# A change to a kernel

A Trainium2 kernel in raw Bass. Each change is traced through the code before it is run; then its result is given, and at the end why.

## The inputs

From the reference program:

~~~python
kernel_name = 'mk_prb_d1_jaxref_r8_3b4b7d'
~~~

The reference program's inputs, by name, type and shape:

~~~text
L0_attn_x: float32 [16, 512, 128]
L0_attn_Wq: float32 [128, 128]
L0_attn_bq: float32 [128]
L0_attn_Wk: float32 [128, 128]
L0_attn_bk: float32 [128]
L0_attn_Wv: float32 [128, 128]
L0_attn_bv: float32 [128]
L0_attn_Wo: float32 [128, 128]
L0_attn_bo: float32 [128]
L0_ffn_gate_w: float32 [32, 128]
L0_ffn_gate_bias: float32 [32]
L0_ffn_expert_gate: float32 [32, 64, 128]
L0_ffn_expert_up: float32 [32, 64, 128]
L0_ffn_expert_down: float32 [32, 128, 64]
L0_ffn_shared_gate: float32 [128, 128]
L0_ffn_shared_up: float32 [128, 128]
L0_ffn_shared_down: float32 [128, 128]
~~~

## The kernel

This version passes the check below. Parts that the changes do not touch are left out, as marked.

~~~python
from contextlib import ExitStack
import numpy as np
import concourse.bass as bass
from concourse import mybir
F32 = mybir.dt.float32
F32R = mybir.dt.float32r
ALU = mybir.AluOpType
ACT = mybir.ActivationFunctionType
AX = mybir.AxisListType
P = 128
B, S, D = 16, 512, 128
TILES = S // P
HEADS, DH = 16, 8
PER, GROUPS = 4, 4
E, I = 32, 64
N_GROUP, TOP_K = 4, 8
PER_GROUP = E // N_GROUP
ROUTED_SCALING = 2.5
EPS = 1e-5
WARM = 40
PAIRS = E // 2
UNITS = PAIRS + 1
NEVER = -3e38
PREP_INPUTS, PREP_LOGITS, PREP_WEIGHTS = 5, 6, 16
FINISH = 3
C_IDENT = 0
C_NEG_W = C_IDENT + P
C_NEG_Q = C_NEG_W + 1
C_NEG_K = C_NEG_Q + 1
C_NEG_AUX = C_NEG_K + 1
C_RANK = C_NEG_AUX + 1
C_POW = C_RANK + TILES * N_GROUP
C_MASK_Q = C_POW + TILES
C_MASK_K = C_MASK_Q + P
C_AUX = C_MASK_K + P
C_END = C_AUX + S
def rows_of(x_rows, b):
    return x_rows[:, bass.ds((b + 1) * TILES, TILES), :]
def expert_phase(nc, t, dram):
    with ExitStack() as ctx:
        def sb(name, shape, dt=F32):
            return ctx.enter_context(nc.sbuf_tensor(name, shape, dt))
        def psum(name, shape):
            return ctx.enter_context(nc.psum_tensor(name, shape, F32))
        def sem(name):
            return ctx.enter_context(nc.semaphore(name))
        x_rows, xt_hi, xt_lo, const = t["x_rows"], t["xt_hi"], t["xt_lo"], t["const"]
        ident = const[:, C_IDENT:C_IDENT + P]
        WIDE = PAIRS * P
        later = x_rows[:, 4 * TILES:(B + 2) * TILES, :].rearrange("p n d -> p (n d)")
        wg_raw, wu_raw, wd_raw = [later[:, n * (WIDE + P):(n + 1) * (WIDE + P)] for n in range(3)]
        wg_hi, wg_lo = sb("wg_hi", [P, WIDE + P], F32R), sb("wg_lo", [P, WIDE + P], F32R)
        wu_hi, wu_lo = sb("wu_hi", [P, WIDE + P], F32R), sb("wu_lo", [P, WIDE + P], F32R)
        wd_hi, wd_lo = sb("wd_hi", [P, WIDE + P], F32R), sb("wd_lo", [P, WIDE + P], F32R)
        gate_w = sb("gate_w", [P, E])
        gate_b = sb("gate_b", [P, TILES, E])
# ... lines 57 to 67 left out
        TG = TILES * N_GROUP
# ... lines 69 to 94 left out
        up_ps = [psum(f"up_ps{n}", [P, S]) for n in range(2)]
        spread_ps = [psum(f"spread_ps{n}", [P, S]) for n in range(2)]
        ffn_ps = psum("ffn_ps", [P, S])
        prep_ps = psum("prep_ps", [P, S])
        x_in = [sem("x_in0"), sem("x_in1")]
        const_in = sem("const_in")
        small_in = sem("small_in")
        pick_in = sem("pick_in")
        wg_in, wu_in, wd_in = sem("wg_in"), sem("wu_in"), sem("wd_in")
        zeroed = sem("zeroed")
        w_rounded = sem("w_rounded")
        w_split = sem("w_split")
        picked = sem("picked")
        has_var, has_rstd, has_xn = sem("has_var"), sem("has_rstd"), sem("has_xn")
        has_xt = sem("has_xt")
        has_w_row = sem("has_w_row")
        has_wt_round = sem("has_wt_round")
        step = sem("step")
        prep_full, prep_free = sem("prep_full"), sem("prep_free")
        gate_full, gate_free = sem("gate_full"), sem("gate_free")
        up_full, up_free = sem("up_full"), sem("up_free")
        spread_full, spread_free = sem("spread_full"), sem("spread_free")
        ffn_free = sem("ffn_free")
        hi_full, hi_used = sem("hi_full"), sem("hi_used")
        lo_full, lo_used = sem("lo_full"), sem("lo_used")
        PREP_USES, PREP_EARLY = 4, 3
        block = ctx.enter_context(nc.Block())
        @block.sync
        def _(sp):
            sp.dma_start(rows_of(x_rows, 0), dram["x"][:, 0:TILES, :]).then_inc(x_in[0], 16)
            sp.dma_start(const[:, :], dram["const"]).then_inc(const_in, 16)
            sp.dma_start(gate_w[:, :], dram["gate_w"]).then_inc(small_in, 16)
            sp.dma_start(gate_b[:, :, :], dram["gate_b"]).then_inc(small_in, 16)
            sp.dma_start(bo[:, :], dram["bo"]).then_inc(small_in, 16)
            sp.dma_start(wg_raw, dram["wg"]).then_inc(wg_in, 16)
            sp.dma_start(wu_raw, dram["wu"]).then_inc(wu_in, 16)
            sp.dma_start(wd_raw, dram["wd"]).then_inc(wd_in, 16)
            sp.dma_start(rows_of(x_rows, 1), dram["x"][:, TILES:2 * TILES, :]).then_inc(x_in[1], 16)
            for n in range(4):
                sp.dma_start(pick_raw[n][0:2 * E, :], dram["pick"][:, n * S:(n + 1) * S]).then_inc(pick_in, 16)
            sp.wait_ge(w_split, 3)
            with sp.Fori(1, B // 2) as it:
                for half in range(2):
                    sp.wait_ge(x_in[half], it * 16)
                    b = it * 2 + half
                    sp.dma_start(rows_of(x_rows, b), dram["x"][:, bass.ds(b * TILES, TILES), :]).then_inc(x_in[half], 16)
            sp.wait_ge(x_in[0], B // 2 * 16)
            sp.dma_start(rows_of(x_rows, B), dram["x"][:, 0:TILES, :]).then_inc(x_in[0], 16)
        @block.gpsimd
        def _(pool):
            for d in range(3):
                pool.memset(beats[d][:, :, :], 0.0).then_inc(zeroed, 1)
            for n in range(2):
                pool.memset(weighted[n][:, :], 0.0).then_inc(zeroed, 1)
                pool.memset(w_hi[n][:, :].bitcast(F32), 0.0).then_inc(zeroed, 1)
                pool.memset(w_lo[n][:, :].bitcast(F32), 0.0).then_inc(zeroed, 1)
            pool.memset(x_rows[:, 0:TILES, :], 0.0).then_inc(zeroed, 1)
            pool.wait_ge(const_in, 16)
            def inverse_deviation(count):
                pool.wait_ge(has_var, count)
                pool.tensor_tensor(rstd[:, :], var_eps[:, :], const[:, C_POW:C_POW + TILES], ALU.pow).then_inc(has_rstd, 1)
            inverse_deviation(1)
            pool.wait_ge(w_rounded, 2)
            pool.tensor_tensor(wu_lo[:, :], wu_raw, wu_hi[:, :].bitcast(F32), ALU.subtract).then_inc(w_split, 1)
            pool.wait_ge(w_rounded, 3)
            pool.tensor_tensor(wd_lo[:, :], wd_raw, wd_hi[:, :].bitcast(F32), ALU.subtract).then_inc(w_split, 1)
            with pool.Fori(0, B // 2) as it:
                for half in range(2):
                    for u in range(UNITS):
                        k = half * UNITS + u
                        done = it * (2 * UNITS) + k
                        pool.wait_ge(hi_full, done + 3)
                        pool.wait_ge(lo_used, done + 2)
                        pool.tensor_tensor(w_lo[k % 2][:, :], weighted[k % 2][:, :], w_hi[k % 2][:, :].bitcast(F32), ALU.subtract).then_inc(lo_full, 1)
                        if u == 0:
                            inverse_deviation(it * 2 + half + 2)
        @block.scalar
        def _(act):
# ... lines 173 to 176 left out
            def copy_inputs(n, splits):
                if splits is not None:
                    act.wait_ge(has_xt, splits)
                act.wait_ge(prep_full, n)
                act.copy(xt_raw[:, :], prep_ps[:, :]).then_inc(prep_free, 1)
            def gate_tanh(n):
                act.wait_ge(prep_full, n)
                act.activation(th[:, :, :].rearrange("p t e -> p (t e)"), prep_ps[:, 0:TILES * E], ACT.Tanh, scale=0.5).then_inc(prep_free, 1)
            def round_weights(n):
                act.wait_ge(prep_full, n)
                act.copy(wt_round[:, :], prep_ps[0:2 * E, :]).then_inc(has_wt_round, 1)
            copy_inputs(1, None)
            gate_tanh(2)
            act.wait_ge(wg_in, 16)
            act.copy(wg_hi[:, :], wg_raw).then_inc(w_rounded, 1)
            act.wait_ge(wu_in, 16)
            act.copy(wu_hi[:, :], wu_raw).then_inc(w_rounded, 1)
            act.wait_ge(small_in, 48)
            act.wait_ge(pick_in, 64)
            for n in range(4):
                act.copy(pick[:, 4 * n:4 * n + 4, :].rearrange("p a b -> p (a b)"), pick_raw[n][0:2 * E, :]).then_inc(picked, 1)
            act.wait_ge(wd_in, 16)
            act.copy(wd_hi[:, :], wd_raw).then_inc(w_rounded, 1)
            round_weights(3)
            act.wait_ge(picked, 4)
            def round_weighted(done, b, u, slot):
                if u == 1:
                    act.wait_ge(up_free, done + 2)
                elif u == 0:
                    act.wait_ge(spread_free, b * PAIRS + 2)
                else:
                    act.wait_ge(spread_free, b * PAIRS + u + 1)
                act.wait_ge(hi_used, done + 1)
                act.wait_ge(lo_full, done + 1)
                act.copy(w_hi[slot][:, :], weighted[slot][:, :]).then_inc(hi_full, 1)
            def finish_ffn(b):
                act.wait_ge(lo_used, (b + 1) * UNITS + 3)
                act.wait_ge(prep_free, (b + 1) * PREP_USES + 1)
                act.activation(ffn_t[:, :], ffn_ps[:, :], ACT.Identity, bias=bo[:, 0:1]).then_inc(ffn_free, 1)
            with act.Fori(0, B // 2) as it:
                for half in range(2):
                    b = it * 2 + half
                    uses = b * PREP_USES + PREP_EARLY
                    for u in range(UNITS):
                        k = half * UNITS + u
                        done = it * (2 * UNITS) + k
                        if u == 2:
                            finish_ffn(b - 1)
                        act.wait_ge(gate_full, done + 1)
                        act.wait_ge(up_free, done + 1)
                        act.activation(silu[k % 2][:, :], gate_ps[k % 2][:, :], ACT.Silu).then_inc(gate_free, 1)
                        round_weighted(done, b, u, (k + 1) % 2)
                        if u == PREP_INPUTS:
                            copy_inputs(uses + 2, b + 1)
                        if u == PREP_LOGITS:
                            gate_tanh(uses + 3)
                        if u == PREP_WEIGHTS:
                            round_weights(uses + 4)
            round_weighted(B * UNITS, B, 0, (B * UNITS + 1) % 2)
            finish_ffn(B - 1)
        @block.vector
        def _(dve):
            V = nc.vector
# ... lines 240 to 243 left out
            def then(instruction):
                instruction.then_inc(step, 1)
                count[1] += 1
                dve.wait_ge(step, count[0] + count[1])
            def variance(b):
                rows = rows_of(x_rows, b)
                for i in range(TILES):
                    last = V.bn_stats(stats[:, i, :], rows[:, i, :])
                then(last)
                V.memset(spare[:, :], 0.0)
                for i in range(TILES):
                    last = V.bn_aggr(mean_var[:, i, :], stats[:, i, :])
                then(last)
                V.tensor_scalar(var_eps[:, :], mean_var[:, :, 1], EPS, None, ALU.add).then_inc(has_var, 1)
            def normalise(b, n):
                rows = rows_of(x_rows, b)
                dve.wait_ge(has_rstd, n)
                for i in range(TILES):
                    last = V.tensor_scalar(xn[:, i, :], rows[:, i, :], mean_var[:, i, 0:1], rstd[:, i:i + 1], ALU.subtract, ALU.mult)
                last.then_inc(has_xn, 1)
            def split_inputs(b, n):
                dve.wait_ge(prep_free, n)
                at = bass.ds(b * S, S)
                then(V.tensor_copy(xt_hi[:, at], xt_raw[:, :]))
                V.tensor_tensor(xt_lo[:, at], xt_raw[:, :], xt_hi[:, at].bitcast(F32), ALU.subtract).then_inc(has_xt, 1)
            def grp(a):
                return a[:, :, :].rearrange("p t (g e) -> p (t g) e", g=N_GROUP)
            def score_experts(n):
                dve.wait_ge(prep_free, n)
                then(V.tensor_scalar(scores[:, :, :], th[:, :, :], 0.5, 0.5, ALU.mult, ALU.add))
                then(V.tensor_tensor(choice[:, :, :], scores[:, :, :], gate_b[:, :, :], ALU.add))
            def pair_off():
                c = grp(choice)
                V.tensor_tensor(hi1[:, :, :], c[:, :, 0:4], c[:, :, 4:8], ALU.max)
                then(V.tensor_tensor(lo1[:, :, :], c[:, :, 0:4], c[:, :, 4:8], ALU.min))
                V.tensor_tensor(hi2[:, :, :], hi1[:, :, 0:2], hi1[:, :, 2:4], ALU.max)
                V.tensor_tensor(lo2a[:, :, :], hi1[:, :, 0:2], hi1[:, :, 2:4], ALU.min)
                then(V.tensor_tensor(lo2b[:, :, :], lo1[:, :, 0:2], lo1[:, :, 2:4], ALU.max))
                then(V.tensor_tensor(lo2[:, :, :], lo2a[:, :, :], lo2b[:, :, :], ALU.max))
            def group_scores():
                V.tensor_tensor(hi3[:, :], hi2[:, :, 0], hi2[:, :, 1], ALU.max)
                V.tensor_tensor(lo3a[:, :], hi2[:, :, 0], hi2[:, :, 1], ALU.min)
                then(V.tensor_tensor(lo3b[:, :], lo2[:, :, 0], lo2[:, :, 1], ALU.max))
                then(V.tensor_tensor(lo3[:, :], lo3a[:, :], lo3b[:, :], ALU.max))
                then(V.tensor_tensor(group_score[:, :, :].rearrange("p t g -> p (t g)"), hi3[:, :], lo3[:, :], ALU.add))
            def choose_groups():
                g = group_score
                for d in (1, 2, 3):
                    last = V.tensor_tensor(beats[d - 1][:, :, d:N_GROUP], g[:, :, 0:N_GROUP - d], g[:, :, d:N_GROUP], ALU.is_ge)
                then(last)
                for d in (1, 2, 3):
                    last = V.tensor_tensor(net[d - 1][:, :, :], beats[d - 1][:, :, d:N_GROUP + d], beats[d - 1][:, :, 0:N_GROUP], ALU.subtract)
                then(last)
                then(V.tensor_tensor(net[0][:, :, :], net[0][:, :, :], net[1][:, :, :], ALU.add))
                then(V.tensor_tensor(net[0][:, :, :], net[0][:, :, :], net[2][:, :, :], ALU.add))
            def mask_groups():
                rank = const[:, C_RANK:C_RANK + TG].rearrange("p (t g) -> p t g", t=TILES)
                then(V.tensor_tensor(group_on[:, :, :], net[0][:, :, :], rank, ALU.is_ge))
                on = group_on[:, :, :].rearrange("p t g -> p (t g)").unsqueeze(2).to_broadcast([P, TG, PER_GROUP])
                then(V.tensor_tensor(grp(masked), grp(choice), on, ALU.mult))
                then(V.tensor_scalar(masked[:, :, :], masked[:, :, :], 0.0, None, ALU.add))
            def choose_experts():
                for i in range(TILES):
                    last = V.max(top8[:, i, :], masked[:, i, :])
                then(last)
            def mark_experts():
                V.memset(spare[:, :], 0.0)
                for i in range(TILES):
                    last = V.match_replace(taken[:, i, :], top8[:, i, :], masked[:, i, :], NEVER)
                then(last)
                then(V.tensor_tensor(chosen[:, :, :], taken[:, :, :], masked[:, :, :], ALU.not_equal))
                then(V.tensor_tensor(chosen[:, :, :], chosen[:, :, :], scores[:, :, :], ALU.mult))
            def weigh_experts():
                then(V.tensor_reduce(w_sum[:, :], chosen[:, :, :], AX.X, ALU.add))
                then(V.tensor_scalar(w_sum[:, :], w_sum[:, :], 1e-20, None, ALU.add))
                then(V.reciprocal(w_sum[:, :], w_sum[:, :]))
                then(V.tensor_scalar(w_sum[:, :], w_sum[:, :], ROUTED_SCALING, None, ALU.mult))
                over = w_sum[:, :].unsqueeze(2).to_broadcast([P, TILES, E])
                for n in range(2):
                    last = V.tensor_tensor(w_row[:, :, n, :], chosen[:, :, :], over, ALU.mult)
                last.then_inc(has_w_row, 1)
            def split_weights(n):
                dve.wait_ge(has_wt_round, n)
                V.scalar_tensor_tensor(wt[:, :], wt_round[:, :].bitcast(F32), const[0:2 * E, C_NEG_W:C_NEG_W + 1],
                                       prep_ps[0:2 * E, :], ALU.mult, ALU.add).then_inc(prep_free, 1)
            def add_output(b):
                dve.wait_ge(prep_full, (b + 1) * PREP_USES + PREP_EARLY + 1)
                rows = rows_of(x_rows, b)
                V.tensor_tensor(rows, prep_ps[:, :].rearrange("p (t d) -> p t d", t=TILES), rows, ALU.add).then_inc(prep_free, 1)
            dve.wait_ge(const_in, 16)
            dve.wait_ge(zeroed, 10)
            dve.wait_ge(x_in[0], 16)
            variance(0)
# ... lines 337 to 342 left out
            steps_each = count[1]
            dve.wait_ge(w_rounded, 1)
            V.tensor_tensor(wg_lo[:, :], wg_raw, wg_hi[:, :].bitcast(F32), ALU.subtract).then_inc(w_split, 1)
            split_weights(1)
            with dve.Fori(0, B // 2) as it:
                for half in range(2):
# ... lines 349 to 351 left out
                    count[1] = 0
                    for u in range(UNITS):
                        k = half * UNITS + u
                        done = it * (2 * UNITS) + k
                        dve.wait_ge(up_full, done + 1)
                        dve.wait_ge(gate_free, done + 3)
                        if u == 0:
                            dve.wait_ge(lo_full, done + 2)
                            V.tensor_tensor(weighted[k % 2][:, :], up_ps[k % 2][:, :], silu[k % 2][:, :], ALU.mult).then_inc(up_free, 1)
                        else:
                            V.tensor_tensor(hidden[k % 2][:, :], up_ps[k % 2][:, :], silu[k % 2][:, :], ALU.mult).then_inc(up_free, 1)
                            pair = b * PAIRS + u - 1
                            dve.wait_ge(up_free, done + 3)
                            dve.wait_ge(spread_full, pair + 1)
                            dve.wait_ge(lo_full, done + 2)
                            V.tensor_tensor(weighted[k % 2][:, :], spread_ps[(u - 1) % 2][:, :], hidden[k % 2][:, :], ALU.mult).then_inc(spread_free, 1)
                        if u == FINISH:
# ... lines 369 to 396 left out
        def _(pe):
            def transpose_inputs(n, use):
                pe.wait_ge(has_xn, n)
                pe.wait_ge(prep_free, use + 1)
                for i in range(TILES):
                    last = pe.transpose(prep_ps[:, i * P:(i + 1) * P], xn[:, i, :], ident)
                last.then_inc(prep_full, 1)
            def route(use):
                pe.wait_ge(prep_free, use + 1)
                for i in range(TILES):
                    last = pe.matmul(prep_ps[:, i * E:(i + 1) * E], xt_raw[:, i * P:(i + 1) * P], gate_w[:, :], start=True, stop=True)
                last.then_inc(prep_full, 1)
            def transpose_weights(n, use):
                pe.wait_ge(has_w_row, n)
                pe.wait_ge(prep_free, use + 1)
                for i in range(TILES):
                    last = pe.matmul(prep_ps[0:2 * E, i * P:(i + 1) * P], w_row[:, i, :, :].rearrange("p a e -> p (a e)"), ident, start=True, stop=True)
                last.then_inc(prep_full, 1)
            def transpose_output(b):
                pe.wait_ge(ffn_free, b + 2)
                pe.wait_ge(prep_free, (b + 1) * PREP_USES + PREP_EARLY + 1)
                for i in range(TILES):
                    last = pe.transpose(prep_ps[:, i * P:(i + 1) * P], ffn_t[:, i * P:(i + 1) * P], ident)
                last.then_inc(prep_full, 1)
            def project(out, hi, lo, u, x_hi, x_lo):
                at = slice(u * P, (u + 1) * P)
                pe.matmul(out[:, :], hi[:, at], x_hi, start=True, stop=False)
                pe.matmul(out[:, :], hi[:, at], x_lo, start=False, stop=False)
                return pe.matmul(out[:, :], lo[:, at], x_hi, start=False, stop=True)
            def down_hi(done, b, u, slot):
                if u == 0:
                    pe.wait_ge(ffn_free, b + 1)
                pe.wait_ge(hi_full, done + 1)
                at = slice(u * P, (u + 1) * P)
                pe.matmul(ffn_ps[:, :], wd_hi[:, at], w_hi[slot][:, :], start=u == 0, stop=False)
                pe.matmul(ffn_ps[:, :], wd_lo[:, at], w_hi[slot][:, :], start=False, stop=False).then_inc(hi_used, 1)
            def down_lo(done, u, slot):
                pe.wait_ge(lo_full, done + 1)
                pe.matmul(ffn_ps[:, :], wd_hi[:, u * P:(u + 1) * P], w_lo[slot][:, :], start=False, stop=u == UNITS - 1).then_inc(lo_used, 1)
            pe.wait_ge(const_in, 16)
            transpose_inputs(1, 0)
            pe.wait_ge(small_in, 48)
            route(1)
            transpose_weights(1, 2)
            pe.wait_ge(w_split, 3)
            pe.wait_ge(picked, 4)
            pe.wait_ge(zeroed, 10)
            pe.matmul(ffn_ps[:, :], wd_hi[:, 0:P], w_hi[0][:, :], start=True, stop=False)
            with pe.Fori(0, B // 2) as it:
                for half in range(2):
                    b = it * 2 + half
                    uses = b * PREP_USES + PREP_EARLY
                    x_hi, x_lo = xt_hi[:, bass.ds(b * S, S)], xt_lo[:, bass.ds(b * S, S)]
                    pe.wait_ge(has_xt, b + 1)
                    for u in range(UNITS):
                        k = half * UNITS + u
                        done = it * (2 * UNITS) + k
                        down_lo(done, (u - 3) % UNITS, (k + 1) % 2)
                        pe.wait_ge(gate_free, done + 1)
                        project(gate_ps[k % 2], wg_hi, wg_lo, u, x_hi, x_lo).then_inc(gate_full, 1)
                        if u == FINISH:
                            transpose_output(b - 1)
                        pe.wait_ge(up_free, done + 1)
                        project(up_ps[k % 2], wu_hi, wu_lo, u, x_hi, x_lo).then_inc(up_full, 1)
                        if u:
                            pair = b * PAIRS + u - 1
                            if u == 1:
                                pe.wait_ge(prep_free, uses + 1)
                            pe.wait_ge(spread_free, pair + 1)
                            pe.matmul(spread_ps[(u - 1) % 2][:, :], pick[:, u - 1, :], wt[:, :], start=True, stop=True).then_inc(spread_full, 1)
                        down_hi(done, b, (u - 2) % UNITS, k % 2)
                        if u == PREP_INPUTS:
                            transpose_inputs(b + 2, uses + 1)
# ... lines 470 to 473 left out
            for n in range(3):
                down_lo(B * UNITS + n, UNITS - 3 + n, (n + 1) % 2)
                if n < 2:
                    down_hi(B * UNITS + n, B - 1, UNITS - 2 + n, n)
            transpose_output(B - 1)
def attention_phase(nc, t, dram):
    with ExitStack() as ctx:
        def sb(name, shape, dt=F32):
            return ctx.enter_context(nc.sbuf_tensor(name, shape, dt))
        def psum(name, shape):
            return ctx.enter_context(nc.psum_tensor(name, shape, F32))
        def sem(name):
            return ctx.enter_context(nc.semaphore(name))
        x_rows, xt_hi, xt_lo, const = t["x_rows"], t["xt_hi"], t["xt_lo"], t["const"]
        ident = const[:, C_IDENT:C_IDENT + P]
        GW = GROUPS * P
        weights = sb("weights", [P, 2 * PER, S])
        wq_raw, wk_raw, wv_raw = weights[:, 0, :], weights[:, 1, :], weights[:, 2, 0:D]
        aux_raw, aux_const = weights[0:3, 4:6, :], weights[0:3, 6:8, :]
        wq = [sb("wq_hi", [D, GW], F32R), sb("wq_lo", [D, GW], F32R)]
        wk = [sb("wk_hi", [D, GW], F32R), sb("wk_lo", [D, GW], F32R)]
        aux = sb("aux", [3, 2, GW], F32R)
        aux_rows = sb("aux_rows", [3, S], F32R)
        masks = sb("masks", [P, 2, P], F32R)
        ident_r = sb("ident_r", [P, P], F32R)
        wv = [sb("wv_hi", [D, D], F32R), sb("wv_lo", [D, D], F32R)]
        wo, bv = sb("wo", [D, D]), sb("bv", [P, D])
        x_seq = [sb("x_seq_hi", [D, S], F32R), sb("x_seq_lo", [D, S], F32R)]
        rounded = sb("rounded", [P, S], F32R)
        q_rows = [sb(f"q_rows{g}", [P, S], F32R) for g in range(2)]
        qm_rows = [sb(f"qm_rows{g}", [P, S], F32R) for g in range(2)]
        k_rows = [sb(f"k_rows{g}", [P, S], F32R) for g in range(2)]
        k_apart = [sb(f"k_apart{g}", [P, PER, S], F32R) for g in range(GROUPS)]
        neg_max = [sb(f"neg_max{n}", [P, TILES, PER]) for n in range(2)]
# ... lines 508 to 518 left out
        weights_in = sem("weights_in")
        zeroed = sem("zeroed")
        weights_scaled, aux_summed, aux_rounded = sem("weights_scaled"), sem("aux_summed"), sem("aux_rounded")
        weights_rounded, weights_split = sem("weights_rounded"), sem("weights_split")
        ones_set = sem("ones_set")
        seq_in = sem("seq_in")
        misc_full, misc_free = sem("misc_full"), sem("misc_free")
# ... lines 526 to 534 left out
        MISC_EARLY, MISC_GROUP, MISC_SEQ = 6, 3, 3 * GROUPS + 1
        MAXIMA = [(3, (0, 1)), (3, (2, 3)), (2, (0, 1)), (2, (2, 3)), (1, (0, 1, 2, 3)), (0, (0, 1, 2, 3))]
        SCORES = [(0, (j,)) for j in range(PER)] + [(1, (j,)) for j in range(PER)] + [(2, (0, 1)), (2, (2, 3)), (3, (0, 1, 2, 3))]
        NM, NS = len(MAXIMA), len(SCORES)
        scored = [4, 8, 10, 11]
        block = ctx.enter_context(nc.Block())
        @block.sync
        def _(sp):
            for dst, name in ((aux_raw, "aux_bias"), (aux_const, "aux_const"), (wk_raw, "wk"), (wq_raw, "wq"), (wv_raw, "wv"),
                              (wo[:, :], "wo"), (bv[:, :], "bv")):
                sp.dma_start(dst, dram[name]).then_inc(weights_in, 16)
            def load_sequence(b):
                for dst, src in zip(x_seq, (xt_hi, xt_lo)):
                    sp.dma_start(dst[:, :].bitcast(F32), src[:, bass.ds(b * S, S)].bitcast(F32)).then_inc(seq_in, 16)
            load_sequence(0)
            with sp.Fori(0, B) as b:
                sp.wait_ge(misc_full, b * MISC_SEQ + MISC_EARLY + MISC_GROUP + 2)
                load_sequence(b + 1)
                sp.wait_ge(result_full, b + 2)
                sp.dma_start(dram["out"][:, bass.ds(b * TILES, TILES), :], result[:, :, :]).then_inc(result_out, 16)
            sp.wait_ge(result_out, (B + 2) * 16)
            sp.wait_ge(seq_in, (B + 1) * 32)
        @block.gpsimd
        def _(pool):
            pool.memset(max_cols[:, :, :].bitcast(F32), 0.0).then_inc(zeroed, 1)
            pool.memset(values[:, :, :, :], 0.0).then_inc(zeroed, 1)
            pool.memset(heads_out[:, :, :], 0.0).then_inc(zeroed, 1)
            pool.memset(sums_t[:, :], 1.0).then_inc(zeroed, 1)
            pool.wait_ge(zeroed, 4)
            pool.memset(values[:, :, :, DH:DH + 1], 1.0).then_inc(ones_set, 1)
            for g in range(GROUPS):
                pool.memset(k_apart[g][:, :, :].bitcast(F32), 0.0).then_inc(zeroed, 1)
        @block.scalar
        def _(act):
            act.sem_inc(score_free, 2)
            act.sem_inc(sums_moved, 1)
            act.wait_ge(weights_in, 7 * 16)
            act.mul(wq_raw, wq_raw, DH ** -0.5).then_inc(weights_scaled, 1)
            act.copy(ident_r[:, :], ident)
            act.copy(masks[:, :, :].rearrange("p a b -> p (a b)"), const[:, C_MASK_Q:C_MASK_Q + 2 * P])
            act.copy(aux_rows[:, :], const[0:3, C_AUX:C_AUX + S])
            act.copy(wk[0][:, :], wk_raw)
            act.copy(wv[0][:, :], wv_raw)
            act.wait_ge(weights_scaled, 1)
            act.copy(wq[0][:, :], wq_raw).then_inc(weights_rounded, 1)
            act.wait_ge(aux_summed, 1)
            act.copy(aux[:, :, :], aux_const).then_inc(aux_rounded, 1)
            def round_projection(misc):
                act.wait_ge(misc_full, misc + 1)
                act.copy(rounded[:, :], misc_ps[:, :]).then_inc(qk_rounded, 1)
            def set_apart(g, split):
                act.wait_ge(misc_free, split)
                for j in (2, 3):
                    rows = slice(32 * j, 32 * j + 32)
                    last = act.copy(k_apart[g][rows, j, :], k_rows[g % 2][rows, :].bitcast(F32))
                last.then_inc(last_apart, 1)
            def move_heads(b):
                act.wait_ge(heads_turned, b + 1)
                act.copy(heads_out_t[:, :], sums_ps[:, :]).then_inc(heads_moved, 1)
            act.wait_ge(zeroed, 8)
            for n in range(4):
                round_projection(n)
                if n % 2:
                    set_apart(n // 2, n + 1)
            with act.Fori(0, B) as b:
                misc0 = b * MISC_SEQ + MISC_EARLY
                for g in range(GROUPS):
                    n = b * GROUPS + g
                    misc = misc0 + g * MISC_GROUP
                    for i, (kb, heads) in enumerate(SCORES):
# ... lines 605 to 615 left out
                        if i == (5 if g else 6):
                            set_apart((g + 2) % GROUPS, misc + 2)
                        if i == 8:
                            round_projection(misc + 1)
                    act.wait_ge(weights_free, (n + 1) * TILES + 2)
                    act.copy(sums_t[:, :], sums_ps[:, :]).then_inc(sums_moved, 1)
            move_heads(B)
        @block.vector
        def _(dve):
            V = nc.vector
            dve.sem_inc(misc_free, 1)
            dve.sem_inc(max_free, 2)
            dve.sem_inc(result_out, 32)
            dve.wait_ge(weights_in, 7 * 16)
            V.scalar_tensor_tensor(aux_const[:, 0, :], aux_raw[:, 0, :], DH ** -0.5, aux_const[:, 0, :], ALU.mult, ALU.add)
            V.tensor_tensor(aux_const[:, 1, :], aux_raw[:, 1, :], aux_const[:, 1, :], ALU.add).then_inc(aux_summed, 1)
            dve.wait_ge(weights_rounded, 1)
            for raw, (hi, lo) in ((wq_raw, wq), (wk_raw, wk), (wv_raw, wv)):
                V.tensor_tensor(lo[:, :], raw, hi[:, :].bitcast(F32), ALU.subtract)
            dve.wait_ge(aux_summed, 1)
            dve.wait_ge(aux_rounded, 1)
            V.scalar_tensor_tensor(aux[:, :, :], aux[:, :, :].bitcast(F32), const[0:3, C_NEG_AUX:C_NEG_AUX + 1],
                                   aux_const, ALU.mult, ALU.add).then_inc(weights_split, 1)
            def split_projection(out, neg, n):
                dve.wait_ge(qk_rounded, n + 1)
                V.scalar_tensor_tensor(out[:, :], rounded[:, :].bitcast(F32), const[:, neg:neg + 1],
                                       misc_ps[:, :], ALU.mult, ALU.add).then_inc(misc_free, 1)
            def maximum(g, n, i):
                qb, heads = MAXIMA[i]
                dve.wait_ge(max_full, n * NM + i + 1)
                keys = (qb + 1) * P
                if len(heads) == 2:
                    rows = max_ps[i % 2][:, :, 0:keys]
                else:
                    rows = max_ps[i % 2][:, :, :].rearrange("p a s -> p (a s)")[:, 0:PER * keys].rearrange("p (h k) -> p h k", k=keys)
                V.tensor_reduce(neg_max[g % 2][:, qb, heads[0]:heads[-1] + 1], rows, AX.X, ALU.max, negate=True).then_inc(max_free, 1)
            def split_maxima(g, n):
                cols = max_cols[:, :, :].rearrange("p t (h r) -> p t h r", r=32)
                dve.wait_ge(max_free, (n + 1) * NM + 2)
                V.tensor_copy(cols[:, :, :, 28], neg_max[g % 2][:, :, :]).then_inc(max_high, 1)
                dve.wait_ge(max_high, n + 1)
                V.tensor_tensor(cols[:, :, :, 29], neg_max[g % 2][:, :, :], cols[:, :, :, 28].bitcast(F32), ALU.subtract).then_inc(max_split, 1)
            def move_values(misc):
                dve.wait_ge(misc_full, misc + 1)
                bias = bv[:, :].rearrange("p (h d) -> p h d", d=DH).unsqueeze(1).to_broadcast([P, TILES, HEADS, DH])
                V.tensor_tensor(values[:, :, :, 0:DH], misc_ps[:, :].rearrange("p (t h d) -> p t h d", t=TILES, d=DH), bias, ALU.add).then_inc(misc_free, 1)
            def add_maxima(g, misc):
                dve.wait_ge(misc_full, misc + 1)
                V.tensor_tensor(qm_rows[g % 2][:, :], misc_ps[:, :], q_rows[g % 2][:, :].bitcast(F32), ALU.add).then_inc(misc_free, 1)
            def set_apart(g, split):
                dve.wait_ge(misc_free, split)
                for j in (0, 1):
                    rows = slice(32 * j, 32 * j + 32)
                    last = V.tensor_copy(k_apart[g][rows, j, :], k_rows[g % 2][rows, :].bitcast(F32))
                last.then_inc(first_apart, 1)
            def divide(g, n):
                dve.wait_ge(sums_turned, n + 1)
                turned = sums_ps[:, :].rearrange("p (t h r) -> p t h r", t=TILES, r=32)
                V.reciprocal(divisor[:, :, :], turned[:, :, :, DH]).then_inc(has_divisor, 1)
                dve.wait_ge(has_divisor, n + 1)
                out = heads_out[:, :, g * 32:(g + 1) * 32].rearrange("p t (h d) -> p t h d", d=DH)
                V.tensor_tensor(out, turned[:, :, :, 0:DH], divisor[:, :, :].unsqueeze(3).to_broadcast([P, TILES, PER, DH]), ALU.mult).then_inc(divided, 1)
            def add_up(b):
                dve.wait_ge(projected, b + 1)
                dve.wait_ge(result_out, (b + 1) * 16)
                V.tensor_tensor(result[:, :, :], sums_ps[:, :].rearrange("p (t d) -> p t d", t=TILES),
                                rows_of(x_rows, b - 1), ALU.add).then_inc(result_full, 1)
            dve.wait_ge(zeroed, 8)
            for n in range(4):
                split_projection((k_rows, q_rows)[n % 2][n // 2], (C_NEG_K, C_NEG_Q)[n % 2], n)
                if n % 2 == 0:
                    set_apart(n // 2, n + 2)
            for i in range(NM):
                maximum(0, 0, i)
            split_maxima(0, 0)
            add_maxima(0, 4)
            maximum(1, 1, 0)
            maximum(1, 1, 1)
            dve.wait_ge(ones_set, 1)
            move_values(5)
            with dve.Fori(0, B) as b:
                misc0 = b * MISC_SEQ + MISC_EARLY
                for g in range(GROUPS):
                    n = b * GROUPS + g
                    misc = misc0 + g * MISC_GROUP
                    new = g % 2
                    divide((g + 3) % GROUPS, n)
                    maximum(g + 1, n + 1, 2)
                    if g == 0:
                        maximum(g + 1, n + 1, 3)
                    dve.wait_ge(first_apart, n + 1)
                    dve.wait_ge(last_apart, n + 1)
                    split_projection(k_rows[new], C_NEG_K, n * 2 + 4)
                    if g == 0:
                        add_up(b)
                    else:
                        maximum(g + 1, n + 1, 3)
                    set_apart((g + 2) % GROUPS, misc + 2)
                    maximum(g + 1, n + 1, 4)
                    split_projection(q_rows[new], C_NEG_Q, n * 2 + 5)
                    maximum(g + 1, n + 1, 5)
                    split_maxima(g + 1, n + 1)
                    add_maxima((g + 1) % GROUPS, misc + 2)
                    maximum(g + 2, n + 2, 0)
                    maximum(g + 2, n + 2, 1)
                move_values(misc0 + GROUPS * MISC_GROUP)
            divide(GROUPS - 1, B * GROUPS)
            add_up(B)
        @block.tensor
        def _(pe):
            pe.sem_inc(weights_free, 2)
            def turn_sums(n):
                pe.wait_ge(sums_moved, n + 1)
                for i in range(TILES):
                    last = pe.transpose(sums_ps[:, i * P:(i + 1) * P], sums_t[:, i * P:(i + 1) * P], ident)
                last.then_inc(sums_turned, 1)
            def scores(g, n, i):
                kb, heads = SCORES[i]
                pe.wait_ge(score_free, n * NS + i + 1)
                cols = S - kb * P
                out = score_ps[i % 2][:, 0:len(heads) * cols].rearrange("p (h c) -> p h c", c=cols)
                for h, head in enumerate(heads):
                    pe.matmul(out[:, h, :], k_apart[g][:, head, kb * P:(kb + 1) * P], qm_rows[g % 2][:, kb * P:], start=h == 0, stop=False)
                pe.matmul(out[:, :, 0:P], ident_r[:, :], masks[:, 1, :].unsqueeze(1).to_broadcast([P, len(heads), P]), start=False, stop=True).then_inc(score_full, 1)
            def turn_heads(b):
                pe.wait_ge(divided, b * GROUPS + 1)
                for i in range(TILES):
                    last = pe.transpose(sums_ps[:, i * P:(i + 1) * P], heads_out[:, i, :], ident)
                last.then_inc(heads_turned, 1)
            def project_output(b):
                pe.wait_ge(heads_moved, b + 1)
                for i in range(TILES):
                    at = slice(i * P, (i + 1) * P)
                    last = pe.matmul(sums_ps[:, at], heads_out_t[:, at], wo[:, :], start=True, stop=True)
                last.then_inc(projected, 1)
            def three_passes(out, lhs, rhs, stop=False):
                pe.matmul(out, lhs[0], rhs[0], start=True, stop=False)
                pe.matmul(out, lhs[0], rhs[1], start=False, stop=False)
                return pe.matmul(out, lhs[1], rhs[0], start=False, stop=stop)
            def project(w, which, g, misc):
                at = slice(g * P, (g + 1) * P)
                pe.wait_ge(misc_free, misc + 1)
                three_passes(misc_ps[:, :], [w[0][:, at], w[1][:, at]], [x_seq[0][:, :], x_seq[1][:, :]])
                pe.matmul(misc_ps[:, :], aux[:, which, at], aux_rows[:, :], start=False, stop=True).then_inc(misc_full, 1)
            def maxima(g, n, i):
                qb, heads = MAXIMA[i]
                pe.wait_ge(max_free, n * NM + i + 1)
                keys = (qb + 1) * P
                each = S // keys
                for a in range(len(heads) // each):
                    out = max_ps[i % 2][:, a, 0:each * keys].rearrange("p (h k) -> p h k", k=keys)
                    for h in range(each):
                        pe.matmul(out[:, h, :], q_rows[g % 2][:, qb * P:(qb + 1) * P], k_apart[g][:, heads[a * each + h], 0:keys], start=h == 0, stop=False)
                    last = pe.matmul(out[:, :, qb * P:keys], ident_r[:, :], masks[:, 0, :].unsqueeze(1).to_broadcast([P, each, P]), start=False, stop=True)
                last.then_inc(max_full, 1)
            def turn_maxima(n, misc):
                pe.wait_ge(max_split, n + 1)
                pe.wait_ge(misc_free, misc + 1)
                for i in range(TILES):
                    last = pe.matmul(misc_ps[:, i * P:(i + 1) * P], max_cols[:, i, :], ident_r[:, :], start=True, stop=True)
                last.then_inc(misc_full, 1)
            def project_values(misc):
                pe.wait_ge(misc_free, misc + 1)
                for i in range(TILES):
                    at = slice(i * P, (i + 1) * P)
                    out = misc_ps[:, at]
                    last = three_passes(out, [x_seq[0][:, at], x_seq[1][:, at]], [wv[0][:, :], wv[1][:, :]], stop=True)
                last.then_inc(misc_full, 1)
            def multiply(g, n, kb):
                pe.wait_ge(score_free, n * NS + scored[kb] + 2)
                for j in range(PER):
                    last = pe.matmul(sums_ps[32 * j:32 * j + 32, kb * P:], values[:, kb, g * PER + j, :],
                                     weights[:, (kb * PER + j) % (2 * PER), 0:S - kb * P], start=kb == 0, stop=kb == TILES - 1)
                last.then_inc(weights_free, 1)
            for _ in range(WARM):
                pe.matmul(misc_ps[:, :], xt_hi[:, 0:P], xt_hi[:, 0:S], start=True, stop=True)
            pe.wait_ge(weights_split, 1)
            pe.wait_ge(zeroed, 8)
            pe.wait_ge(seq_in, 32)
            for g in range(2):
                project(wk, 1, g, 2 * g)
                project(wq, 0, g, 2 * g + 1)
            pe.wait_ge(misc_free, 3)
            pe.wait_ge(first_apart, 1)
            pe.wait_ge(last_apart, 1)
            for i in range(NM):
                maxima(0, 0, i)
            turn_maxima(0, 4)
            pe.wait_ge(misc_free, 5)
            pe.wait_ge(first_apart, 2)
            pe.wait_ge(last_apart, 2)
            for i in range(2):
                maxima(1, 1, i)
            project_values(5)
            with pe.Fori(0, B) as b:
                misc0 = b * MISC_SEQ + MISC_EARLY
                for g in range(GROUPS):
                    n = b * GROUPS + g
                    misc = misc0 + g * MISC_GROUP
                    pe.wait_ge(misc_free, misc if g == 0 else misc + 1)
                    new = (g + 2) % GROUPS
                    def project_keys():
                        if g == 2:
                            pe.wait_ge(seq_in, (b + 2) * 32)
                        project(wk, 1, new, misc)
                    scores(g, n, 0)
                    scores(g, n, 1)
                    if g:
                        project_keys()
                    turn_sums(n)
                    maxima((g + 1) % GROUPS, n + 1, 2)
                    scores(g, n, 2)
                    scores(g, n, 3)
                    maxima((g + 1) % GROUPS, n + 1, 3)
                    if g == 0:
                        turn_heads(b)
# ... lines 832 to 839 left out
                    scores(g, n, 6)
                    maxima((g + 1) % GROUPS, n + 1, 4)
                    if g == 0:
                        pe.wait_ge(result_full, b + 1)
                        pe.wait_ge(misc_free, misc + 1)
                        multiply(g, n, 0)
                    scores(g, n, 7)
                    project(wq, 0, new, misc + 1)
                    scores(g, n, 8)
                    multiply(g, n, 1)
                    scores(g, n, 9)
                    maxima((g + 1) % GROUPS, n + 1, 5)
                    scores(g, n, 10)
                    multiply(g, n, 2)
                    pe.wait_ge(misc_free, misc + 3)
                    pe.wait_ge(first_apart, n + 3)
                    pe.wait_ge(last_apart, n + 3)
                    maxima(new, n + 2, 0)
                    turn_maxima(n + 1, misc + 2)
                    maxima(new, n + 2, 1)
                    multiply(g, n, 3)
                project_values(misc0 + GROUPS * MISC_GROUP)
# ... lines 862 to 864 left out
def constants():
# ... lines 866 to 869 left out
    row = p % 32
    c[(row >= 20) & (row < 28), C_NEG_Q] = -1
    c[(row >= 12) & (row < 20), C_NEG_K] = -1
    c[1, C_NEG_AUX] = -1
    c[:, C_RANK:C_RANK + TILES * N_GROUP] = 2 - np.tile(np.arange(N_GROUP), TILES)
    c[:, C_POW:C_POW + TILES] = -0.5
    c[:, C_MASK_Q:C_MASK_Q + P] = np.where(p[None, :] > p[:, None], -1e30, 0)
    c[:, C_MASK_K:C_MASK_K + P] = np.where(p[:, None] > p[None, :], -1e30, 0)
    c[0:2, C_AUX:] = 1
    c[2, C_AUX:] = np.arange(S)
    return c
def attention_constants():
# ... lines 882 to 894 left out
def program(nc, dram, phases=2):
    with ExitStack() as ctx:
        def sb(name, shape, dt=F32):
            return ctx.enter_context(nc.sbuf_tensor(name, shape, dt))
        t = {
            "x_rows": sb("x_rows", [P, (B + 2) * TILES, D]),
            "xt_hi": sb("xt_hi", [P, (B + 1) * S], F32R),
            "xt_lo": sb("xt_lo", [P, (B + 1) * S], F32R),
            "const": sb("const", [P, C_END]),
        }
        expert_phase(nc, t, dram)
        if phases == 2:
            attention_phase(nc, t, dram)
        else:
            with ExitStack() as c2:
                done = c2.enter_context(nc.semaphore("done"))
                block = c2.enter_context(nc.Block())
                @block.sync
                def _(sp):
                    sp.dma_start(dram["out"], t["x_rows"][:, TILES:(B + 1) * TILES, :]).then_inc(done, 16)
                    sp.wait_ge(done, 16)
def layout(a):
    f = {k: np.asarray(v) for k, v in a.items()}
# ... lines 918 to 922 left out
    def padded(w, starts):
        out = np.zeros((w.shape[0], HEADS, 32), np.float32)
        for at in starts:
            out[:, :, at:at + DH] = w.reshape(-1, HEADS, DH)
        return out.reshape(-1, HEADS * 32)
# ... lines 928 to 948 left out
def build(nc, arrays, phases=2):
    dram = {n: nc.dram_tensor("in_" + n, a.shape, mybir.dt.from_np(a.dtype), kind="ExternalInput").ap() for n, a in arrays.items()}
    dram["x"] = dram["x"].rearrange("(n p) d -> p n d", p=P)
    dram["out"] = nc.dram_tensor("out", (B, S, D), F32, kind="ExternalOutput").ap().rearrange("b (n p) d -> p (b n) d", p=P)
    program(nc, dram, phases)
def kernel(**inputs):
    import concourse.bacc as bacc
    from concourse.bass_utils import run_bass_kernel_spmd
    nc = bacc.Bacc("TRN2", target_bir_lowering=False, num_devices=1)
    arrays = {n: np.ascontiguousarray(a) for n, a in layout(inputs).items()}
    build(nc, arrays)
    r = run_bass_kernel_spmd(nc, [{"in_" + n: a for n, a in arrays.items()}], core_ids=[0])
    return r.results[0]["out"]
~~~

## The check

Each version is built for the chip and then run in the instruction-level simulator with its race detector on. The run must end, and the outputs must be finite and agree with the reference within bounds. A version can fail by a data race, a semaphore race, a deadlock, NaN or inf, wrong values, a read of memory that it has not written, or a refusal by the build. The simulator fills memory that was never written with NaN and refuses most reads of bytes that still belong to an earlier tile.

## Change 1, to the kernel above

~~~diff
--- before.py
+++ after.py
@@ -104,6 +104,7 @@
         zeroed = sem("zeroed")
         w_rounded = sem("w_rounded")
         w_split = sem("w_split")
+        wd_split = sem("wd_split")
         picked = sem("picked")
         has_var, has_rstd, has_xn = sem("has_var"), sem("has_rstd"), sem("has_xn")
         has_xt = sem("has_xt")
@@ -132,7 +133,8 @@
             sp.dma_start(rows_of(x_rows, 1), dram["x"][:, TILES:2 * TILES, :]).then_inc(x_in[1], 16)
             for n in range(4):
                 sp.dma_start(pick_raw[n][0:2 * E, :], dram["pick"][:, n * S:(n + 1) * S]).then_inc(pick_in, 16)
-            sp.wait_ge(w_split, 3)
+            sp.wait_ge(w_split, 2)
+            sp.wait_ge(wd_split, 1)
             with sp.Fori(1, B // 2) as it:
                 for half in range(2):
                     sp.wait_ge(x_in[half], it * 16)
@@ -157,7 +159,7 @@
             pool.wait_ge(w_rounded, 2)
             pool.tensor_tensor(wu_lo[:, :], wu_raw, wu_hi[:, :].bitcast(F32), ALU.subtract).then_inc(w_split, 1)
             pool.wait_ge(w_rounded, 3)
-            pool.tensor_tensor(wd_lo[:, :], wd_raw, wd_hi[:, :].bitcast(F32), ALU.subtract).then_inc(w_split, 1)
+            pool.tensor_tensor(wd_lo[:, :], wd_raw, wd_hi[:, :].bitcast(F32), ALU.subtract).then_inc(wd_split, 1)
             with pool.Fori(0, B // 2) as it:
                 for half in range(2):
                     for u in range(UNITS):
@@ -426,6 +428,8 @@
             def down_hi(done, b, u, slot):
                 if u == 0:
                     pe.wait_ge(ffn_free, b + 1)
+                if u == UNITS - 2:
+                    pe.wait_ge(wd_split, 1)
                 pe.wait_ge(hi_full, done + 1)
                 at = slice(u * P, (u + 1) * P)
                 pe.matmul(ffn_ps[:, :], wd_hi[:, at], w_hi[slot][:, :], start=u == 0, stop=False)
@@ -438,7 +442,7 @@
             pe.wait_ge(small_in, 48)
             route(1)
             transpose_weights(1, 2)
-            pe.wait_ge(w_split, 3)
+            pe.wait_ge(w_split, 2)
             pe.wait_ge(picked, 4)
             pe.wait_ge(zeroed, 10)
             pe.matmul(ffn_ps[:, :], wd_hi[:, 0:P], w_hi[0][:, :], start=True, stop=False)
@@ -451,9 +455,9 @@
                     for u in range(UNITS):
                         k = half * UNITS + u
                         done = it * (2 * UNITS) + k
-                        down_lo(done, (u - 3) % UNITS, (k + 1) % 2)
                         pe.wait_ge(gate_free, done + 1)
                         project(gate_ps[k % 2], wg_hi, wg_lo, u, x_hi, x_lo).then_inc(gate_full, 1)
+                        down_lo(done, (u - 3) % UNITS, (k + 1) % 2)
                         if u == FINISH:
                             transpose_output(b - 1)
                         pe.wait_ge(up_free, done + 1)
@@ -569,16 +573,16 @@
             act.sem_inc(score_free, 2)
             act.sem_inc(sums_moved, 1)
             act.wait_ge(weights_in, 7 * 16)
+            act.copy(wk[0][:, :], wk_raw).then_inc(weights_rounded, 1)
             act.mul(wq_raw, wq_raw, DH ** -0.5).then_inc(weights_scaled, 1)
+            act.wait_ge(aux_summed, 1)
+            act.copy(aux[:, :, :], aux_const).then_inc(aux_rounded, 1)
+            act.copy(aux_rows[:, :], const[0:3, C_AUX:C_AUX + S]).then_inc(ones_set, 1)
+            act.wait_ge(weights_scaled, 1)
+            act.copy(wq[0][:, :], wq_raw).then_inc(weights_rounded, 1)
             act.copy(ident_r[:, :], ident)
             act.copy(masks[:, :, :].rearrange("p a b -> p (a b)"), const[:, C_MASK_Q:C_MASK_Q + 2 * P])
-            act.copy(aux_rows[:, :], const[0:3, C_AUX:C_AUX + S])
-            act.copy(wk[0][:, :], wk_raw)
-            act.copy(wv[0][:, :], wv_raw)
-            act.wait_ge(weights_scaled, 1)
-            act.copy(wq[0][:, :], wq_raw).then_inc(weights_rounded, 1)
-            act.wait_ge(aux_summed, 1)
-            act.copy(aux[:, :, :], aux_const).then_inc(aux_rounded, 1)
+            act.copy(wv[0][:, :], wv_raw).then_inc(weights_rounded, 1)
             def round_projection(misc):
                 act.wait_ge(misc_full, misc + 1)
                 act.copy(rounded[:, :], misc_ps[:, :]).then_inc(qk_rounded, 1)
@@ -630,12 +634,14 @@
             V.scalar_tensor_tensor(aux_const[:, 0, :], aux_raw[:, 0, :], DH ** -0.5, aux_const[:, 0, :], ALU.mult, ALU.add)
             V.tensor_tensor(aux_const[:, 1, :], aux_raw[:, 1, :], aux_const[:, 1, :], ALU.add).then_inc(aux_summed, 1)
             dve.wait_ge(weights_rounded, 1)
-            for raw, (hi, lo) in ((wq_raw, wq), (wk_raw, wk), (wv_raw, wv)):
-                V.tensor_tensor(lo[:, :], raw, hi[:, :].bitcast(F32), ALU.subtract)
+            V.tensor_tensor(wk[1][:, :], wk_raw, wk[0][:, :].bitcast(F32), ALU.subtract)
             dve.wait_ge(aux_summed, 1)
             dve.wait_ge(aux_rounded, 1)
             V.scalar_tensor_tensor(aux[:, :, :], aux[:, :, :].bitcast(F32), const[0:3, C_NEG_AUX:C_NEG_AUX + 1],
                                    aux_const, ALU.mult, ALU.add).then_inc(weights_split, 1)
+            for n, raw, (hi, lo) in ((2, wq_raw, wq), (3, wv_raw, wv)):
+                dve.wait_ge(weights_rounded, n)
+                V.tensor_tensor(lo[:, :], raw, hi[:, :].bitcast(F32), ALU.subtract).then_inc(weights_split, 1)
             def split_projection(out, neg, n):
                 dve.wait_ge(qk_rounded, n + 1)
                 V.scalar_tensor_tensor(out[:, :], rounded[:, :].bitcast(F32), const[:, neg:neg + 1],
@@ -681,17 +687,20 @@
                 V.tensor_tensor(result[:, :, :], sums_ps[:, :].rearrange("p (t d) -> p t d", t=TILES),
                                 rows_of(x_rows, b - 1), ALU.add).then_inc(result_full, 1)
             dve.wait_ge(zeroed, 8)
-            for n in range(4):
-                split_projection((k_rows, q_rows)[n % 2][n // 2], (C_NEG_K, C_NEG_Q)[n % 2], n)
-                if n % 2 == 0:
-                    set_apart(n // 2, n + 2)
-            for i in range(NM):
-                maximum(0, 0, i)
+            for g in range(2):
+                split_projection(k_rows[g], C_NEG_K, 2 * g)
+                set_apart(g, 2 * g + 2)
+                if g:
+                    maximum(0, 0, 2)
+                    maximum(0, 0, 3)
+                split_projection(q_rows[g], C_NEG_Q, 2 * g + 1)
+                maximum(0, 0, 4 * g)
+                maximum(0, 0, 4 * g + 1)
             split_maxima(0, 0)
             add_maxima(0, 4)
             maximum(1, 1, 0)
             maximum(1, 1, 1)
-            dve.wait_ge(ones_set, 1)
+            dve.wait_ge(ones_set, 2)
             move_values(5)
             with dve.Fori(0, B) as b:
                 misc0 = b * MISC_SEQ + MISC_EARLY
@@ -790,22 +799,29 @@
             for _ in range(WARM):
                 pe.matmul(misc_ps[:, :], xt_hi[:, 0:P], xt_hi[:, 0:S], start=True, stop=True)
             pe.wait_ge(weights_split, 1)
-            pe.wait_ge(zeroed, 8)
+            pe.wait_ge(ones_set, 2)
             pe.wait_ge(seq_in, 32)
-            for g in range(2):
-                project(wk, 1, g, 2 * g)
-                project(wq, 0, g, 2 * g + 1)
+            project(wk, 1, 0, 0)
+            pe.wait_ge(weights_split, 2)
+            project(wq, 0, 0, 1)
             pe.wait_ge(misc_free, 3)
             pe.wait_ge(first_apart, 1)
             pe.wait_ge(last_apart, 1)
-            for i in range(NM):
-                maxima(0, 0, i)
+            project(wk, 1, 1, 2)
+            maxima(0, 0, 0)
+            maxima(0, 0, 1)
+            maxima(0, 0, 2)
+            maxima(0, 0, 3)
+            project(wq, 0, 1, 3)
+            maxima(0, 0, 4)
+            maxima(0, 0, 5)
             turn_maxima(0, 4)
             pe.wait_ge(misc_free, 5)
             pe.wait_ge(first_apart, 2)
             pe.wait_ge(last_apart, 2)
             for i in range(2):
                 maxima(1, 1, i)
+            pe.wait_ge(weights_split, 3)
             project_values(5)
             with pe.Fori(0, B) as b:
                 misc0 = b * MISC_SEQ + MISC_EARLY
~~~

### Trace

1. Hunks in order.
- Expert phase: new semaphore `wd_split`.
- SP: `w_split` 3 becomes `w_split` 2 plus `wd_split` 1, ahead of the loads into `x_rows`.
- Pool: the `wd_lo` subtraction now increments `wd_split`.
- PE `down_hi`: waits for `wd_split` when `u == UNITS - 2`.
- PE prologue: `w_split` 3 becomes 2.
- PE loop: `down_lo` moves behind the gate projection (`ffn_ps`, `gate_ps`, `lo_used`).
- Attention ACT: prologue reordered; increments on `weights_rounded` (three) and `ones_set`.
- Attention DVE: splits reordered, `weights_split` now reaches 3; projections and maxima interleaved; `ones_set` 2.
- Attention PE: `zeroed` 8 replaced by `ones_set` 2; projections and maxima interleaved; waits for `weights_split` 2 and 3.

2. Semaphore totals. `w_split` now has two increments, from DVE (`wg_lo`) and Pool (`wu_lo`). Both waits ask for 2, the full total, so no choice of increments is possible. `wd_split` has one increment and waits of 1. These counts close.

3. SP reloading. The raw weights live in `x_rows`. SP needs the readers of `wg_raw`, `wu_raw` and `wd_raw` done. `wd_lo` completes after `w_rounded` 3, hence after ACT's copy out of `wd_raw`; with `wd_split` 1 and `w_split` 2 all six reads are done. Closed.

4. Who now orders `wd_lo` before PE? The first loop trip has u = 0 and calls `down_hi(done, b, (u - 2) % UNITS, k % 2)` with index 15 = `UNITS - 2`. The new wait is met there, before the first `wd_lo` matmul. Later indices follow on the same PE queue. Closed for `wd_lo`.

5. Who orders `wd_hi` before PE? The old `w_split` 3 did this as well: Pool's third split waited for `w_rounded` 3, which is `act.copy(wd_hi[:, :], wd_raw).then_inc(w_rounded, 1)`. The first PE reader of `wd_hi` is not in `down_hi`. It is the prologue's `pe.matmul(ffn_ps[:, :], wd_hi[:, 0:P], w_hi[0][:, :], start=True, stop=False)`. Its remaining waits are `w_split` 2, `picked` 4, `zeroed` 10 and those of the three earlier prep steps.

Taking each in turn:
- `w_split` 2 is met by `wg_lo`, after `w_rounded` 1, and `wu_lo`, after `w_rounded` 2. Neither follows the third copy.
- `picked` 4 comes from the four pick copies. On ACT these stand before `act.wait_ge(wd_in, 16)` and the `wd_hi` copy, so their completion says nothing about it.
- `zeroed` 10 is Pool's memsets: 3 + 6 + 1.
- `transpose_weights(1, 2)` waits for `has_w_row` 1 and `prep_free` 3. The ACT releases are `copy_inputs(1, None)` and `gate_tanh(2)`, both before the `wg_hi` copy. `has_w_row` comes from DVE's routing, which needs that tanh.
- `has_wt_round`, which does follow the `wd_hi` copy on ACT, is awaited by DVE in `split_weights(1)`, behind its `wg_lo` increment; PE does not wait on it here.

6. Could something else close this? The lines left out in the DVE prologue (337 to 342) lie before the `w_rounded` 1 wait and hold the first routing; the ACT lines 173 to 176 lie before its copies. Nothing printed suggests a wait for the third rounding there. The engines run independent streams, and the Trainium skill's architecture overview says they synchronise only through semaphores. So ACT's write of `wd_hi[:, 0:P]` and PE's read of it have no order.

Is the overlap plausible in time? After `wu_hi`, Pool's `wu_lo` has 17 × 128 = 2176 elements per partition, at about 2.6 cycles about 4.7 µs. ACT meanwhile does four 512-column copies and one of 2176, near 4 to 5 µs, plus any DMA wait. The two ends lie close together. A late `wd` load or a late pick load makes PE read `wd_hi` while it is written, or before. This is a finding: a data race.

7. Second reader. The first `down_lo(0, 14, 1)` reads `wd_hi[:, 14*128:15*128]` before the `wd_split` wait in `down_hi`. It is ahead only of waits for `has_xt`, `gate_free` and `lo_full`, whose early increments are start-up ones. It too is unordered with the copy.

8. Can the moved `down_lo` deadlock? At trip `done`, the gate projection needs `gate_free >= done + 1`. DVE's `done + 3` wait for the current Silu implies two start-up increments, so PE needs only Silu `done - 2`. `finish_ffn` at u = 2 waits for `lo_used` of `b*17 + 3`, met by PE trip 2's `down_lo`; the gate projection before it needs only Silu 0 of that b, which stands ahead of `finish_ffn` on ACT. No cycle. The accumulation into `ffn_ps` keeps its order: index 16's `down_lo` still precedes index 0's `start` at u = 2.

9. Attention prologue. `weights_rounded` 1, 2, 3 are `wk`, `wq`, `wv`, all on ACT in order. DVE waits 1, then 2 and 3 before each subtraction. `weights_split` 1 follows `wk[1]` on the in-order DVE queue and covers `aux`. `ones_set` 2 is the sum of one Pool and one ACT increment, so PE has `aux_rows`. `ident_r` and `masks` precede ACT's `set_apart`, whose `last_apart` 1 PE awaits before `maxima`. The zeroing of `k_apart` is awaited by both DVE and ACT before their `set_apart`. Closed.

10. Attention interleave, counts. `misc_free` starts at 1. K0 and Q0 splits bring it to 3, the PE wait. `project(wk, 1, 1, 2)` needs 3. Maxima 0 to 3 need `max_free` 1 to 4: two at the start, then DVE's maxima 0 and 1, which stand before the K1 split. `project(wq, 0, 1, 3)` needs `misc_free` 4, the K1 split. DVE's maxima 2 and 3 come before the Q1 split and PE issues theirs before that projection. Maxima 4 and 5 need 5 and 6. `turn_maxima(0, 4)` needs 5. No cycle; `set_apart(1, 4)` needs 4, met by K1.

11. Weighing. The attention rewrite and the moved `down_lo` hold. The split of the third weight's semaphore moved `wd_lo`'s order to `down_hi` but lost `wd_hi`'s order for the prologue matmul and the first `down_lo`. The missing order exists on every schedule, and a race detector that judges by semaphores meets it at the prologue matmul. If the copy has not started by then, it would show as an unwritten read, which is less likely. The forecast is a data race on `wd_hi`.

Verdict before the run: it fails with a data race (chance of passing: 8 in 100).

### Result

The version failed with a data race.

~~~text
RaceCondition: Single-core race (core 0)
READ(wd_hi) without proper synchronization with prior op WRITE(wd_hi) which is Activation instruction #9, but this READ is only synchronized with Activation instructions through #8.
Prior Instruction I-345 : ACT TensorCopy wait:S[wd_in]>=16 out=[dt.float32r@wd_hi_set:[[2176, 128], [1, 2176]]] in=[dt.float32@x_rows_set+6400:[[9216, 128], [1, 2176]]]  update:S[w_rounded]++1
Current Instruction I-1701 :  PE Matmult wait:S[zeroed]>=10 out=[dt.float32@ffn_ps_set:[[512, 128], [1, 512]]] in=[dt.float32r@w_hi0_set:[[512, 128], [1, 512]], dt.float32r@wd_hi_set:[[2176, 128], [1, 128]]] start_tensor_calc=True stop_tensor_calc=False tile_size=(128, 128) tile_position=(0, 0) 
~~~

## Trying a fix

Step 5 found this fault. The message's WRITE is ACT instruction #9, the `wd_hi` copy; its READ, I-1701, is the prologue matmul, ordered only through #8. Waiting there for `w_rounded` 3 supplies the order, also for step 7's first `down_lo`.

~~~diff
--- before.py
+++ after.py
@@ -444,4 +444,5 @@
             transpose_weights(1, 2)
             pe.wait_ge(w_split, 2)
+            pe.wait_ge(w_rounded, 3)
             pe.wait_ge(picked, 4)
             pe.wait_ge(zeroed, 10)
~~~

The third `w_rounded` increment is the `wd_hi` copy's, and all three come from ACT in order, so the prologue matmul and every later reader follow it. ACT needs only `prep_full` 2, already issued by PE, and loads before that copy, so no cycle arises. `wd_lo` keeps its later `wd_split` wait. The remaining risk is a fault in the moved `down_lo` or the attention prologue, hidden until now; their printed counts close. Chance of passing: 89 in 100.

The patched version passed the check.

The passing run confirms that the added wait orders the `wd_hi` copy before both PE readers that steps 5 and 7 name; the patched version was not run on a chip. It cures the fault. All three `w_rounded` increments are ACT copies in order, so no lower count would do. It gives up any overlap of PE's first projections with the `wd_hi` copy; `wd_lo` keeps the later wait that the change gave it. The wait could also stand directly before the prologue matmul.

## Why change 1 failed

The rule is the one on the Trainium skill's overview page: engines run their own streams and synchronize only through semaphores. Before the change, Pool's `pool.wait_ge(w_rounded, 3)` stood in front of its second `w_split` increment, so PE's wait for 3 ordered the ACT copy as well as `wd_lo`.

A chip lacks the order as well. PE could read old bytes of `wd_hi`; the effect on values is not run.

The trace in hindsight. Step 5 decided it. Its recount of the waits left before the prologue matmul, and the counts of `misc_free` and `max_free` in step 10, agree with the printed code, save that step 5 omits PE's waits for `const_in` and `small_in`, which count loads alone, and calls Pool's second split its third.

One sentence of step 7 is wrong, though its conclusion holds: the first `down_lo` stands behind, not ahead of, the waits for `has_xt`, `gate_free` and `lo_full`. `has_xt` 1 is likely not a start-up increment either: `split_inputs` gives it, probably called for sequence 0 in the left-out lines 337 to 342, which stand before DVE's `w_rounded` 1 wait. That does not follow the `wd_hi` copy.

Step 6 rested partly on left-out lines and on estimated times; the message settles the missing order, not the times.

Step 9 passes over `sums_t`, which the dropped `zeroed` 8 also covered for PE. Pool's `ones_set` increment comes after `pool.wait_ge(zeroed, 4)`, so `ones_set` 2 still orders that memset.

The passing run of the patched version bears out steps 8 to 10 in the simulator: no deadlock from the moved `down_lo` or the attention interleave.

To carry over. When a wait is lowered because one increment moves to a new semaphore, list every buffer the old count ordered, by the increment itself or through the incrementing engine's own waits, here `wd_lo` and `wd_hi`, and check the first access to each behind the lowered wait.
